# A change to a kernel

A Trainium2 kernel in raw Bass. Each change is traced through the code before it is run; then its result is given, and at the end why.

## The inputs

From the reference program:

~~~python
kernel_name = 'mk_xattn_ffn_d1_seqx_r4_42dba7'
~~~

The reference program's inputs, by name, type and shape:

~~~text
x: float32 [4, 512, 512]
ctx_2048: float32 [4, 512, 512]
L0_xattn_q_w: float32 [512, 2048]
L0_xattn_q_b: float32 [2048]
L0_xattn_k_w: float32 [512, 2048]
L0_xattn_k_b: float32 [2048]
L0_xattn_v_w: float32 [512, 2048]
L0_xattn_v_b: float32 [2048]
L0_xattn_ki_w: float32 [512, 2048]
L0_xattn_ki_b: float32 [2048]
L0_xattn_vi_w: float32 [512, 2048]
L0_xattn_vi_b: float32 [2048]
L0_xattn_o_w: float32 [2048, 512]
L0_xattn_o_b: float32 [512]
L0_xattn_nq_s: float32 [2048]
L0_xattn_nkt_s: float32 [2048]
L0_xattn_nki_s: float32 [2048]
L0_ffn_w1: float32 [1408, 512]
L0_ffn_w2: float32 [512, 1408]
L0_ffn_w3: float32 [1408, 512]
~~~

## The kernel

This version passes the check below. Parts that the changes do not touch are left out, as marked.

~~~python
from contextlib import ExitStack
import concourse.bass as bass
from concourse import mybir
ALU = mybir.AluOpType
ACT = mybir.ActivationFunctionType
F32 = mybir.dt.float32
F16 = mybir.dt.float16
BF16 = mybir.dt.bfloat16
U32 = mybir.dt.uint32
AX = mybir.AxisListType
RMAX = bass.bass_isa.ReduceOp.max
RADD = bass.bass_isa.ReduceOp.add
P = 128
NB, S, D = 4, 512, 512
H, DH = 16, 128
INNER = H * DH
N_IMG = 257
NT = S // P
NK = D // P
NC = 4
HC = H // NC
# ... lines 22 to 29 left out
TINY = 2.0 ** -40
EXP_MASK = 0x7F800000
W_NAMES = ["q", "k", "ki", "v", "vi", "o"]
WQ, WK, WKI, WV, WVI, WO = range(6)
V_QB, V_KB, V_KIB, V_VB, V_VIB, V_NQ, V_NKT, V_NKI = range(8)
def build(nc, x, ctx_in, q_w, q_b, k_w, k_b, v_w, v_b, ki_w, ki_b, vi_w, vi_b, o_w, o_b,
          nq_s, nkt_s, nki_s, w1, w2, w3, out):
    ctx = ExitStack()
    with ctx:
        def sb(name, shape, dt):
            return ctx.enter_context(nc.sbuf_tensor(name, shape, dt))
        def pb(name, shape, dt=F32):
            return ctx.enter_context(nc.psum_tensor(name, shape, dt))
        def sem(name):
            return ctx.enter_context(nc.semaphore(name))
# ... lines 45 to 47 left out
        qt = sb("qt", [P, 2, H, S], F16)
        kt = sb("kt", [P, 2, H, S], F16)
        vt = sb("vt", [P, 2, NT, INNER], F16)
        wa = sb("wa", [P, 2, 2, NK, 512], F16)
        wb = sb("wb", [P, 2, 2, NK, 512], F16)
# ... lines 53 to 60 left out
        otmp = sb("otmp", [P, 512], F32)
# ... lines 62 to 66 left out
        ob_row = sb("ob_row", [1, 512], F32)
        obb = sb("obb", [P, 512], F32)
        ident = sb("ident", [P, P], F32)
        ones = sb("ones", [P, P], F32)
# ... lines 71 to 73 left out
        par = sb("par", [P, 8, H], F32)
        bvo = sb("bvo", [P, H], F32)
        mx = sb("mx", [P, 24], F32)
        amx = sb("amx", [P, 24], F32)
        sw = sb("sw", [P, 6], F32)
        uw = sb("uw", [P, 6], F32)
        msc = sb("msc", [P, 3], F32)
        isc = sb("isc", [P, 3], F32)
        pfn = sb("pfn", [P, 3], F32)
        sc = sb("sc", [P, 24], F32)
# ... lines 84 to 90 stand in the diff
        lnm = sb("lnm", [P, TILES, 2], F32)
        lnf = sb("lnf", [P, 5, TILES], F32)
        rq = sb("rq", [P, 4, NT], F32)
        fmx = sb("fmx", [P, 6], F32)
        ffac = sb("ffac", [P, 3, TILES], F32)
        fhs = sb("fhs", [P, 2], F32)
        smax = sb("smax", [P, 8, 2], F32)
        snmax = sb("snmax", [P, 8, 2], F32)
        ssum = sb("ssum", [P, 8, 2], F32)
        srec = sb("srec", [P, 8, 2], F32)
        stage = [qt[:, :, :, :].bitcast(F32).rearrange("p a h s -> p (a h s)"),
# ... lines 102 to 129 left out
        f_d = otmp[:, :]
        psum = pb("psum", [P, 8, 512])
        bank = [psum[:, i, :] for i in range(8)]
        x_bank = [bank[5], bank[6], bank[7], bank[5]]
        s_bank, t_bank, o_bank = bank[0:4], bank[4:6], bank[6:8]
        s_const = sem("constants_made")
        s_identb = sem("bf16_identity_made")
        s_stage = [sem(f"stage{i}_loaded") for i in range(3)]
        s_raw32 = [sem(f"raw_chunk{i}_loaded") for i in range(2)]
# ... lines 139 to 144 stand in the diff
        s_rnd = sem("ffn_weight_rounded")
        s_whi = sem("weight_high_made")
        s_wlo = sem("weight_low_made")
        s_wst = [sem(f"split_chunk_of_w{n}_stored") for n in ("a0", "a1", "b0", "b1")]
# ... lines 149 to 165 left out
        s_wal = [sem(f"wa{j}_loaded") for j in range(2)]
        s_wbl = [sem(f"wb{j}_loaded") for j in range(2)]
        s_qk = sem("qk_tile_multiplied")
        s_qkt = sem("qk_tile_read")
        s_qks = sem("qk_square_made")
        s_qkh = sem("qk_high_made")
        s_qkl = sem("qk_low_made")
        s_acc = sem("squares_summed")
        s_accz = sem("accumulators_zeroed")
        s_ssq = sem("norms_multiplied")
        s_v = sem("v_tile_multiplied")
# ... lines 177 to 184 stand in the diff
        s_tmm = sem("probabilities_transposed")
        s_pth = sem("pt_high_made")
        s_ptl = sem("pt_low_made")
        s_pv = sem("values_multiplied")
# ... lines 189 to 194 stand in the diff
        s_mid = sem("x_mid_stored")
        s_fw = [sem(f"ffn_{n}_loaded") for n in ("gate", "up", "down")]
        s_xall = [sem("x_mid_of_batch_0_loaded"), sem("x_mid_of_other_batches_loaded")]
        s_lnk = sem("residual_statistics_kept")
# ... lines 199 to 203 left out
        s_fxr = sem("ffn_x_scaled_copy_made")
        s_fxq = sem("ffn_x_quantised")
        s_fxt = sem("ffn_x_transposed")
        s_fxe = sem("ffn_x_evacuated")
# ... lines 208 to 211 left out
        s_hq = sem("hidden_quantised")
        s_ht = sem("hidden_transposed")
        s_he = sem("hidden_evacuated")
# ... lines 215 to 217 left out
        s_fout = sem("ffn_out_stored")
# ... lines 219 to 230 left out
        def head(buf, part, h):
            return one(buf[:, part, bass.ds(h, 1), :])
        def rwait(eng, s, value):
            eng.wait_ge(s, value)
            eng.nop(nofuse=True)
# ... lines 236 to 243 stand in the diff
                  [(WVI, 0, 2), (WV, 0, 0)], [(WVI, 1, 3), (WV, 1, 1)],
                  [(WVI, 2, 2), (WV, 2, 0)], [(WVI, 3, 3), (WV, 3, 1)],
                  [(WO, 0, 0), (WO, 2, 2)], [(WO, 1, 1), (WO, 3, 3)]]
        ORDER = [e for group in SPLITS for e in group]
        def numbered(step):
            n0 = sum(len(g) for g in SPLITS[:step])
            return [(n0 + i,) + e for i, e in enumerate(SPLITS[step])]
        def made(w, c):
            return [e[:2] for e in ORDER].index((w, c)) + 1
        def slot_of(slot):
            return (wa, wb)[slot // 2][:, slot % 2]
        def chunks(eng, first, c0, c1):
            if first:
# ... lines 257 to 260 left out
        def slots(eng, first):
            for cc in chunks(eng, first, 0, 2):
                for j in range(2):
# ... lines 264 to 275 stand in the diff
                return None
            return gg, qq
        def pipeline(eng, slot):
            for g in (0, 1):
                for q in range(SLOTS):
                    slot(g, q)
            with eng.Fori(2, TURNS) as g:
                for q in range(SLOTS):
                    slot(g, q)
            for g in (TURNS, TURNS + 1):
                for q in range(SLOTS):
# ... lines 287 to 305 left out
        def _(sp):
            for v in range(8):
                sp.dma_start(par_rows[v * H:(v + 1) * H, :],
                             par_dram[v].rearrange("(h d) -> h d", h=H)).then_inc(s_par, 16)
            sp.dma_start(ob_row[0:1, :], o_b.rearrange("(a n) -> a n", a=1)).then_inc(s_obb, 16)
# ... lines 311 to 342 left out
            def first_batch():
                for n, (w, c, slot) in enumerate(ORDER):
                    sp.wait_ge(s_wlo, n + 1)
# ... lines 346 to 351 left out
                    if (w, c) == (WV, 1):
                        sp.wait_ge(s_qkl, 32 + CR4)
                        sp.wait_ge(s_acc, 32 + CR4)
# ... lines 355 to 359 left out
            def store_mid(b):
                rwait(sp, s_lnm, 8 * b + 8)
                sp.dma_start(x_mid[bass.ds(b, 1)].rearrange("b p t n -> (b p) t n"), xres[:, :, :])\
                  .then_inc(s_mid, 16)
            def batch(b, first, last):
                if first:
                    first_batch()
# ... lines 367 to 376 stand in the diff
                for c in range(NC):
                    if c < 2:
                        load(wb[:, c % 2], s_wbl[c % 2], WKI, c)
                    sp.wait_ge(s_qk, b * 32 + (c + 3) * HC)
                    if c >= 2:
                        load(wb[:, c % 2], s_wbl[c % 2], WKI, c)
                    load(wa[:, c % 2], s_wal[c % 2], WK, c)
                for c in range(NC):
                    if c < 2:
                        sp.wait_ge(s_qk, b * 32 + 16 + (c + 3) * HC)
                    else:
                        sp.wait_ge(s_v, b * 20 + (c - 1) * 5)
                    load(wb[:, c % 2], s_wbl[c % 2], WVI, c)
                    load(wa[:, c % 2], s_wal[c % 2], WV, c)
                    if c == 1 and not last:
                        sp.wait_ge(s_qkl, b * 32 + 32 + CR4)
                        rwait(sp, s_acc, b * 32 + 32 + CR4)
# ... lines 394 to 402 left out
            sp.wait_ge(s_vlo, 20 * NB + CR5)
            sp.dma_start(w1t, ffn_t[0, :, :]).then_inc(s_fw[0], 16)
            sp.wait_ge(s_pv, NB * H + CR2)
            sp.dma_start(xall_b[:, 0], x_mid_b[:, 0]).then_inc(s_xall[0], 16)
            sp.wait_ge(s_op, 4 * NB + CR4)
# ... lines 408 to 412 left out
            with sp.Fori(0, TILES) as t:
                rwait(sp, s_fy, t + 1 + CR1)
                sp.dma_start(out_view[bass.ds(t, 1)].rearrange("t p n -> (t p) n"), f_y).then_inc(s_fout, 16)
            sp.wait_ge(s_fout, 16 * TILES + 1)
        @block.gpsimd
        def _(pool):
            pool.memset(ident[:, :], 0.0).then_inc(s_const, 1)
            pool.memset(ones[:, :], 1.0).then_inc(s_const, 1)
            pool.memset(unmagic[:, :], -MAGIC).then_inc(s_identb, 1)
            pool.wait_ge(s_const, 2)
            pool.affine_select(out=ident[:, :], in_=ident[:, :], compare_op=ALU.not_equal, fill=1.0, base=0,
# ... lines 424 to 430 stand in the diff
                if kind == "f":
                    pool.wait_ge(s_mx, n + 2)
                    pool.partition_all_reduce(amx[:, w:w + 1], mx[:, w:w + 1], P, RADD).then_inc(s_amx, 1)
            def context_max(b):
                rwait(pool, s_cmx, b + 1)
                pool.partition_all_reduce(amx[:, 17:18], mx[:, 17:18], P, RMAX).then_inc(s_camx, 1)
            def batch(b, first, last):
                for ph, dst in ((0, qt), (1, kt)):
                    with pool.Fori(0, NC) as c:
                        for i in range(4):
                            n = b * 32 + ph * 16 + c * 4 + i
# ... lines 442 to 452 stand in the diff
                        rwait(pool, s_rec, b * 64 + gg * SLOTS + qq + 1)
                        pool.tensor_scalar(buf[:, qq, 0:N_IMG], buf[:, qq, 0:N_IMG], srec[:, qq, 0:1], SP_,
# ... lines 455 to 466 stand in the diff
            pool.partition_all_reduce(amx[:, 3:17], mx[:, 3:17], P, RMAX).then_inc(s_amx, 1)
            batches(pool, batch)
            def x_quant(t):
                rwait(pool, s_fa, (t + 1) * FA_PER)
                rwait(pool, s_fxq, t + CR1)
                pool.tensor_scalar(f_xr, f_x, fhs[:, 0:1], MAGIC, ALU.mult, ALU.add).then_inc(s_fxr, 1)
                rwait(pool, s_fxr, t * 2 + 1 + CR1)
                pool.tensor_scalar(f_xr, f_xr, MAGIC + 127.0, MAGIC - 128.0, ALU.min, ALU.max).then_inc(s_fxr, 1)
                rwait(pool, s_fxr, t * 2 + 2 + CR1)
                rwait(pool, s_fxe, t + CR1)
                pool.tensor_scalar(f_xq, f_xr, MAGIC, None, ALU.subtract).then_inc(s_fxq, 1)
            def final(t):
                rwait(pool, s_fyr, t + 1 + CR1)
                rwait(pool, s_fout, 16 * t + CR1)
                pool.tensor_tensor(f_y, f_d, xrow(t), ALU.add).then_inc(s_fy, 1)
# ... lines 482 to 485 left out
                    x_quant(t + 2)
            x_quant(0)
            x_quant(1)
# ... lines 489 to 495 stand in the diff
            m = 0
            for w in range(3):
                act.wait_ge(s_rnd, w + 1)
                if w:
                    act.wait_ge(s_ttr, 6 * w)
                act.activation(tern, stage[ITEMS.index(("f", w)) % 3][:, 0:NF * D], ACT.Identity,
                               bias=unmagic[:, 0:1]).then_inc(s_tern, 1)
# ... lines 503 to 505 left out
                for g, nb in enumerate(BLK):
                    act.wait_ge(s_ttr, m + 1)
                    src = bank[m % 2].bitcast(BF16)[:, 0:nb * P]
                    act.activation(wtr[:, col:col + nb * P], src, ACT.Copy).then_inc(s_tev, 1)
                    col += nb * P
                    m += 1
            def split_high(step):
                for n, w, c, slot in numbered(step):
# ... lines 514 to 517 left out
                    if step > 8:
                        act.wait_ge(s_v, (step - 8) * 5)
                    elif step:
                        act.wait_ge(s_qk, step * HC)
                    act.activation(slot_of(slot)[:, 0].rearrange("p k n -> p (k n)"), raw[n % 2],
                                   ACT.Identity, scale=sw[:, w:w + 1]).then_inc(s_whi, 1)
# ... lines 524 to 526 left out
            def x_high(b):
                for k in range(NK):
                    act.wait_ge(s_itr, b * 8 + k + 1)
                    act.activation(xt[:, 0, k, :], x_bank[k], ACT.Identity, scale=SX).then_inc(s_ihi, 1)
# ... lines 531 to 535 left out
            def batch(b, first, last):
# ... lines 537 to 541 left out
                for c in chunks(act, first, 0, NC):
                    for i in range(4):
# ... lines 544 to 547 left out
                        act.activation(bufa[:, i, :], bank[i], ACT.Identity,
                                       scale=avec[:, 0, bass.ds(h, 1)], bias=bvec[:, 0, bass.ds(h, 1)])\
                           .then_inc(s_qkt, 1)
                        rwait(act, s_acc, n + 1)
                        act.activation(bufb[:, i, :], bank[i], ACT.Square,
                                       scale=sc[:, 1:2], bias=par[:, V_QB, bass.ds(h, 1)])\
# ... lines 554 to 556 left out
                for c in chunks(act, first, 0, NC):
                    for i in range(4):
# ... lines 559 to 562 left out
                        act.activation(bufa[:, i, 0:N_IMG], bank[i][:, 0:N_IMG], ACT.Identity,
                                       scale=avec[:, 2, bass.ds(h, 1)], bias=bvec[:, 2, bass.ds(h, 1)])
                        act.activation(bufa[:, i, N_IMG:S], bank[i][:, N_IMG:S], ACT.Identity,
                                       scale=avec[:, 1, bass.ds(h, 1)], bias=bvec[:, 1, bass.ds(h, 1)])\
                           .then_inc(s_qkt, 1)
                        rwait(act, s_acc, n + 1)
                        act.activation(bufb[:, i, 0:N_IMG], bank[i][:, 0:N_IMG], ACT.Square,
                                       scale=sc[:, 3:4], bias=par[:, V_KIB, bass.ds(h, 1)])
                        act.activation(bufb[:, i, N_IMG:S], bank[i][:, N_IMG:S], ACT.Square,
                                       scale=sc[:, 2:3], bias=par[:, V_KB, bass.ds(h, 1)])\
                           .then_inc(s_qks, 1)
                    if first:
                        split_high(5 + c)
                for c in range(NC):
                    for i in range(5):
# ... lines 578 to 580 left out
                        if i == 4:
                            rwait(act, s_vlo, n - 1 + CR5)
                        cs = sc[0:rows, 5:6] if i in (2, 3) else sc[0:rows, 6:7]
                        act.activation(vt[0:rows, 0, t, c * 512:(c + 1) * 512], bank[i][0:rows, :],
                                       ACT.Identity, scale=cs).then_inc(s_vhi, 1)
                    if first:
                        split_high(9 + c)
                    if c == 0:
                        act.wait_ge(s_bch, b * CH_PER + CH_RQ)
                        act.activation(rq[:, 1, :], rq[:, 0, :], ACT.Sqrt).then_inc(s_sqn, 1)
                        act.wait_ge(s_bch, b * CH_PER + CH_RK)
                        act.activation(rtmp[:, 1, :], rtmp[:, 0, :], ACT.Sqrt).then_inc(s_sqn, 1)
                    if c == 1 and not last:
                        layernorm_root(b + 1)
                    if c == 2 and not last:
                        x_high(b + 1)
                if not last:
                    context_high(b + 1)
                if first:
                    act.wait_ge(s_wlo, len(ORDER))
                def slot(g, q):
                    at = tile_at(g, q, LAG_EXP)
# ... lines 603 to 609 stand in the diff
                                       bias=snmax[:, qq, 1:2], accum_out=ssum[:, qq, 1:2]).then_inc(s_exp, 1)
                    at = tile_at(g, q, LAG_T)
                    if at:
                        gg, qq = at
                        i, n = qq % NT, b * 64 + gg * SLOTS + qq
                        act.wait_ge(s_tmm, n + 1 + CR8)
                        if i == 0:
                            act.wait_ge(s_pv, b * H + gg * 2 + qq // NT + 1)
                        act.activation(pth[:, qq // NT, :, i * P:(i + 1) * P],
                                       t_bank[i % 2].rearrange("p (j s) -> p j s", j=NT), ACT.Copy)\
                           .then_inc(s_pth, 1)
# ... lines 621 to 634 stand in the diff
            context_high(0)
            batches(act, batch)
            act.wait_ge(s_lnf, 1)
            act.activation(lnf[:, 1, :], lnf[:, 0, :], ACT.Sqrt).then_inc(s_fsq, 1)
            def x_norm(t):
                rwait(act, s_fxr, 2 * t) if not isinstance(t, int) or t else None
                act.activation(f_x, xrow(t), ACT.Identity, scale=lnf[:, 1, bass.ds(t, 1)],
                               bias=lnf[:, 4, bass.ds(t, 1)]).then_inc(s_fxn, 1)
            def x_evac(t):
                act.wait_ge(s_fxt, t + 1)
                act.activation(f_xqt, bank[0].bitcast(BF16)[:, 0:512], ACT.Copy).then_inc(s_fxe, 1)
            def silu(t, f):
# ... lines 647 to 649 left out
                act.activation(f_sg[:, c0:c0 + n], bank[1 + 2 * (f % 2)][:, 0:n], ACT.Silu,
                               scale=ffac[:, 0, bass.ds(t, 1)]).then_inc(s_sil, 1)
            def h_quant(t):
                act.wait_ge(s_hr, t * 2 + 2 + CR1)
                act.activation(f_hq, f_h2, ACT.Identity, bias=unmagic[:, 0:1]).then_inc(s_hq, 1)
            def h_evac(t):
                for u, (c0, n) in enumerate(((0, 1024), (1024, F - 1024))):
                    act.wait_ge(s_ht, t * 2 + u + 1)
                    act.activation(f_hqt[:, c0:c0 + n], bank[5 + u].bitcast(BF16)[:, 0:n], ACT.Copy)\
                       .then_inc(s_he, 1)
# ... lines 660 to 675 left out
            def down_scaled(t):
                act.wait_ge(s_y, t + 1)
                rwait(act, s_fy, t + CR1)
                act.activation(f_d, bank[7], ACT.Copy, scale=ffac[:, 2, bass.ds(t, 1)]).then_inc(s_fyr, 1)
# ... lines 680 to 689 left out
        def _(dve):
            n_ch = [0]
            def step(ins):
# ... lines 693 to 699 stand in the diff
                kind, w = ITEMS[n]
                st = stage[n % 3]
                dve.wait_ge(s_stage[n % 3], 16 * (n // 3 + 1))
                if kind == "a":
# ... lines 704 to 707 left out
                dve.tensor_reduce(mx[:, w:w + 1], st, AX.X, ALU.add, apply_absolute_value=True).then_inc(s_mx, 1)
                dve.wait_ge(s_amx, w + 1)
                step(dve.tensor_scalar(msc[:, w:w + 1], amx[:, w:w + 1], 1.0 / (F * D), EPS_Q, ALU.mult, ALU.max))
                step(dve.reciprocal(isc[:, w:w + 1], msc[:, w:w + 1]))
                step(dve.tensor_scalar(st, st, isc[:, w:w + 1], MAGIC, ALU.mult, ALU.add))
# ... lines 713 to 719 stand in the diff
            step(dve.tensor_tensor(bvo[:, :], par[:, V_VB, :], par[:, V_VIB, :], ALU.add))
            for n in range(6):
                item(n)
            A = {n: amx[:, 3 + i:4 + i] for i, n in enumerate(W_NAMES)}
            B = lambda v: amx[:, 9 + v:10 + v]
            def chain(s, per, t):
                m = [0]
                def link(ins, wait=True):
                    m[0] += 1
                    ins.then_inc(s, 1)
                    if wait:
                        rwait(dve, s, t * per + m[0])
# ... lines 732 to 773 left out
            def split_low(step):
                for n, w, c, slot in numbered(step):
                    dve.wait_ge(s_whi, n + 1)
                    high, low = (slot_of(slot)[:, a].rearrange("p k n -> p (k n)") for a in range(2))
                    dve.scalar_tensor_tensor(out=low, in0=raw[n % 2], scalar=sw[:, w:w + 1], in1=high,
                                             op0=ALU.mult, op1=ALU.subtract).then_inc(s_wlo, 1)
            def batch(b, first, last):
# ... lines 781 to 795 left out
                link(dve.tensor_scalar(sc[:, 16:17], sc[:, 20:21], B(V_VIB), None, ALU.add))
                link(dve.tensor_scalar(sc[:, 12:17].bitcast(U32), sc[:, 12:17].bitcast(U32), EXP_MASK, None,
                                       ALU.bitwise_and))
                link(dve.scalar_tensor_tensor(out=sc[:, 12:15], in0=sc[:, 12:15], scalar=2.0 ** -13,
                                              in1=pfn[:, 0:3], op0=ALU.mult, op1=ALU.mult), False)
                link(dve.tensor_scalar(sc[:, 15:17], sc[:, 15:17], 2.0 ** -14, None, ALU.mult))
                link(dve.reciprocal(gsc[:, :], sc[:, 12:17]))
                for g in range(3):
                    link(dve.tensor_scalar(bvec[:, g, :], par[:, V_NQ + g, :], gsc[:, g:g + 1], None, ALU.mult),
                         wait=(g == 2))
                for g in range(3):
                    link(dve.tensor_scalar(avec[:, g, :], bvec[:, g, :], sc[:, 1 + g:2 + g], None, ALU.mult), False)
                for g in range(3):
                    link(dve.tensor_tensor(bvec[:, g, :], bvec[:, g, :], par[:, V_QB + g, :], ALU.mult), False)
# ... lines 810 to 816 stand in the diff
                assert m[0] == CH_SC, m[0]
                for ph, dst, acc in ((0, qt, acc_q), (1, kt, acc_k)):
                    for c in chunks(dve, first, 0, NC):
                        for i in range(4):
# ... lines 821 to 823 left out
                            dve.tensor_tensor(head(dst, 1, h), bufa[:, i, :], head(dst, 0, h), ALU.subtract)\
                               .then_inc(s_qkl, 1)
                            dve.wait_ge(s_qks, n + 1 + CR4)
                            dve.wait_ge(s_acc, n + CR4)
                            dve.tensor_tensor(acc[:, :], acc[:, :], bufb[:, i, :], ALU.add).then_inc(s_acc, 1)
                        if first:
# ... lines 830 to 855 left out
                for c in range(NC):
                    for i in range(5):
# ... lines 858 to 860 left out
                        cs = sc[0:rows, 5:6] if i in (2, 3) else sc[0:rows, 6:7]
                        high, low = (vt[0:rows, a, t, c * 512:(c + 1) * 512] for a in range(2))
                        dve.scalar_tensor_tensor(out=low, in0=bank[i][0:rows, :], scalar=cs, in1=high,
                                                 op0=ALU.mult, op1=ALU.subtract).then_inc(s_vlo, 1)
                    if first:
# ... lines 866 to 868 left out
                    if c == 1 and not last:
                        layernorm(b + 1)
                    if c == 2 and not last:
# ... lines 872 to 877 stand in the diff
                        gg, qq = at
                        i, n = qq % NT, b * 64 + gg * SLOTS + qq
                        dve.wait_ge(s_pth, n + 1)
# ... lines 881 to 886 stand in the diff
                        dve.wait_ge(s_exp, b * 64 + gg * SLOTS + qq + 1)
                        dve.reciprocal(srec[:, qq, :], ssum[:, qq, :]).then_inc(s_rec, 1)
                    at = tile_at(g, q, LAG_MAX)
                    if at:
                        gg, qq = at
                        i, n = qq % NT, b * 64 + gg * SLOTS + qq
                        dve.wait_ge(s_smm, n + 1)
                        rwait(dve, s_tmm, n + 1)
                        for k, (c0, c1) in enumerate(((0, N_IMG), (N_IMG, S))):
                            ins = dve.tensor_tensor_reduce(out=buf[:, qq, c0:c1], in0=s_bank[i][:, c0:c1],
                                                           in1=rkb[:, c0:c1], scale=rq[:, 2, i:i + 1],
# ... lines 898 to 905 stand in the diff
                    dve.wait_ge(s_op, b * 4 + i + 1 + CR4)
                    dve.scalar_tensor_tensor(out=xres[:, i, :], in0=s_bank[i], scalar=sc[:, 4:5],
                                             in1=xres[:, i, :], op0=ALU.mult, op1=ALU.add).then_inc(s_res, 1)
                for i in range(4):
                    rwait(dve, s_res, b * 4 + i + 1 + CR4)
# ... lines 911 to 915 left out
                dve.tensor_copy(lnm[:, bass.ds(b * NT, NT), :], lnag[:, :, :]).then_inc(s_lnk, 1)
# ... lines 917 to 923 left out
            step(dve.tensor_scalar(amx[:, 14:17], amx[:, 14:17], TINY, None, ALU.max))
            step(dve.tensor_scalar(pfn[:, :].bitcast(U32), amx[:, 14:17].bitcast(U32), EXP_MASK, None,
                                   ALU.bitwise_and))
            step(dve.tensor_scalar(amx[:, 3:9], amx[:, 3:9], TINY, None, ALU.max))
            step(dve.tensor_scalar(uw[:, :].bitcast(U32), amx[:, 3:9].bitcast(U32), EXP_MASK, None,
# ... lines 929 to 935 stand in the diff
            def lf(ins):
                nf[0] += 1
                ins.then_inc(s_lnf, 1)
                dve.wait_ge(s_lnf, nf[0])
            lf(dve.tensor_scalar(lnf[:, 0, :], lnm[:, :, 1], EPS_LN, None, ALU.add))
            dve.wait_ge(s_fsq, 1)
            lf(dve.reciprocal(lnf[:, 2, :], lnf[:, 1, :]))
            lf(dve.tensor_tensor(lnf[:, 3, :], lnf[:, 2, :], lnf[:, 2, :], ALU.mult))
            lf(dve.tensor_tensor(lnf[:, 3, :], lnf[:, 3, :], lnf[:, 0, :], ALU.mult))
            lf(dve.tensor_scalar(lnf[:, 3, :], lnf[:, 3, :], -0.5, 1.5, ALU.mult, ALU.add))
# ... lines 946 to 955 left out
            def x_scales(t):
                rwait(dve, s_fa, t * FA_PER + 2)
                dve.reciprocal(fhs[:, 0:1], fmx[:, 1:2]).then_inc(s_fa, 1)
                dve.tensor_scalar(ffac[:, 0:2, bass.ds(t, 1)].rearrange("p a b -> p (a b)"), msc[:, 0:2], fmx[:, 1:2],
                                  None, ALU.mult).then_inc(s_fa, 1)
            def hidden(t, f):
                c0, n = FCH[f]
                dve.wait_ge(s_sil, t * 3 + f + 1)
                rwait(dve, s_hr, 2 * t + CR1)
# ... lines 965 to 972 left out
            def h_scale(t):
# ... lines 974 to 981 left out
                rwait(dve, s_hq, t + CR1)
                dve.tensor_scalar(f_h2, f_h, fhs[:, 1:2], MAGIC, ALU.mult, ALU.add).then_inc(s_hr, 1)
                rwait(dve, s_hr, 2 * t + 1 + CR1)
# ... lines 985 to 1009 left out
        def _(pe):
            for s, n in ((s_tmm, CR8), (s_pv, CR2), (s_op, CR4)):
                pe.sem_inc(s, n)
# ... lines 1013 to 1020 stand in the diff
                pe.wait_ge(s_tern, w + 1)
                na = NF if w < 2 else NK
                tv = tern.rearrange("p (a n) -> p a n", a=na)
                blocks = [(a, k) for k in range(D // P) for a in range(NF)] if w < 2 else \
                         [(a, k) for k in range(NF) for a in range(NK)]
                at = 0
                for nb in BLK:
                    if m >= 2:
                        pe.wait_ge(s_tev, m - 1)
                    for q in range(nb):
                        a, k = blocks[at + q]
                        mm = pe.transpose(bank[m % 2].bitcast(BF16)[:, q * P:(q + 1) * P],
                                          tv[:, a, k * P:(k + 1) * P], identb[:, :])
                    mm.then_inc(s_ttr, 1)
# ... lines 1035 to 1037 left out
            def triple(dst, lh, ll, rh, rl, first, last):
                pe.matmul(dst, lh, rh, start=first, stop=False)
                pe.matmul(dst, lh, rl, start=False, stop=False)
                return pe.matmul(dst, ll, rh, start=False, stop=last)
            def project(dst, lhs, rhs):
                for k in range(NK):
                    mm = triple(dst, lhs(0, k), lhs(1, k), rhs(0, k), rhs(1, k), k == 0, k == NK - 1)
                return mm
            def transpose_x(b):
                pe.wait_ge(s_xn, 4 * b + 4)
                for k in range(NK):
                    if k == 3:
                        pe.wait_ge(s_ilo, 8 * b + 1)
                    for t in range(NT):
                        mm = pe.transpose(x_bank[k][:, t * P:(t + 1) * P], bufb[:, t, k * P:(k + 1) * P],
                                          ident[:, :])
                    mm.then_inc(s_itr, 1)
            def transpose_context(b):
                pe.wait_ge(s_cmx, b + 1)
                pe.wait_ge(s_ilo, 8 * b + 4)
                for k in range(NK):
                    for t in range(NT):
                        mm = pe.transpose(bank[4 + k][:, t * P:(t + 1) * P], bufa[:, t, k * P:(k + 1) * P],
                                          ident[:, :])
                    mm.then_inc(s_itr, 1)
            def output_tile(h, i, first, last):
                w = (wa, wb)[h // (2 * HC)][:, h // HC % 2]
                return triple(s_bank[i], qt[:, 0, h, i * P:(i + 1) * P], qt[:, 1, h, i * P:(i + 1) * P],
# ... lines 1066 to 1078 stand in the diff
                        mm.then_inc(s_qk, 1)
                for cc, j in slots(pe, first):
                    if first:
                        pe.wait_ge(s_wlo, max(made(WKI, cc * 2 + j), made(WK, cc * 2 + j)))
# ... lines 1083 to 1085 left out
                    for i in range(HC):
                        pe.wait_ge(s_qks, b * 32 + 16 + (cc * 2 + j) * 4 + i + 1)
                        project(bank[i][:, 0:N_IMG], lambda a, k: wb[:, j, a, k, i * P:(i + 1) * P],
                                lambda a, k: ct[:, a, k, 0:N_IMG])
                        mm = project(bank[i][:, N_IMG:S], lambda a, k: wa[:, j, a, k, i * P:(i + 1) * P],
                                     lambda a, k: ct[:, a, k, N_IMG:S])
                        mm.then_inc(s_qk, 1)
                pe.wait_ge(s_acc, b * 32 + 16 + CR4)
                for i in range(NT):
                    mm = pe.matmul(bank[5][:, i:i + 1], acc_q[:, i * P:(i + 1) * P], ones[:, 0:1],
                                   start=True, stop=True)
                mm.then_inc(s_ssq, 1)
                rwait(pe, s_qks, b * 32 + 32 + CR4)
                for c in range(NC):
                    cc, j = c // 2, c % 2
                    if first:
                        pe.wait_ge(s_wlo, max(made(WVI, c), made(WV, c)))
# ... lines 1103 to 1105 left out
                    for i in range(5):
                        pe.wait_ge(s_vlo, b * 20 + c * 5 + i + 1)
                        w = wa if i in (2, 3) else wb
                        cols = slice(i * P, (i + 1) * P) if i < 4 else slice(N_IMG - 1, N_IMG)
                        mm = project(bank[i][0:cols.stop - cols.start, :], lambda a, k: ct[:, a, k, cols],
                                     lambda a, k: w[:, j, a, k, :])
                        mm.then_inc(s_v, 1)
                    if c == 0:
                        pe.wait_ge(s_acc, b * 32 + 32 + CR4)
                        pe.matmul(bank[7], ones[:, :], acc_k[:, :], start=True, stop=True).then_inc(s_ssq, 1)
                    if c == 2 and not last:
                        pe.wait_ge(s_bch, b * CH_PER + CH_RK)
                        transpose_x(b + 1)
# ... lines 1119 to 1129 stand in the diff
                    at = tile_at(g, q, LAG_T)
                    if at:
                        gg, qq = at
                        i, n = qq % NT, b * 64 + gg * SLOTS + qq
                        if isinstance(g, int) and g == 0 and qq == 0 and not last:
                            pe.wait_ge(s_ilo, 8 * b + 16)
                        pe.wait_ge(s_pn, n + 1)
                        pe.wait_ge(s_ptl, n + 1)
                        for j in range(NT):
                            mm = pe.transpose(t_bank[i % 2][:, j * P:(j + 1) * P], buf[:, qq, j * P:(j + 1) * P],
                                              ident[:, :])
                        mm.then_inc(s_tmm, 1)
                    at = tile_at(g, q, LAG_PV)
                    if at and at[1] % NT < 2:
# ... lines 1144 to 1150 stand in the diff
                                        j == 0, j == NT - 1)
                        if half == 1:
                            mm.then_inc(s_pv, 1)
                    if isinstance(g, int) and g == TURNS and q < 7:
                        if q == 0:
                            for j in range(2):
                                if first:
                                    pe.wait_ge(s_wlo, len(ORDER))
# ... lines 1159 to 1172 stand in the diff
                            mm.then_inc(s_op, 1)
            pe.wait_ge(s_ch, PAR_STEPS)
            transpose_x(0)
            transpose_context(0)
# ... lines 1177 to 1179 left out
            def x_turn(t):
                pe.wait_ge(s_fxq, t + 1 + CR1)
                pe.wait_ge(s_fxe, t + CR1)
                for k in range(NK):
                    mm = pe.transpose(bank[0].bitcast(BF16)[:, k * P:(k + 1) * P], f_xq[:, k * P:(k + 1) * P],
                                      identb[:, :])
                mm.then_inc(s_fxt, 1)
            def gate_up(t):
                pe.wait_ge(s_fxe, t + 1 + CR1)
                for f, (c0, n) in enumerate(FCH):
                    pe.wait_ge(s_h, t * 3 + f // 2 + CR3)
                    for u, w in enumerate((w1t, w3t)):
                        for k in range(NK):
                            mm = pe.matmul(bank[1 + u + 2 * (f % 2)][:, 0:n], f_xqt[:, k * P:(k + 1) * P],
                                           w[:, k * F + c0:k * F + c0 + n], start=(k == 0), stop=(k == NK - 1))
                    mm.then_inc(s_gu, 1)
            def h_turn(t):
                pe.wait_ge(s_hq, t + 1 + CR1)
                pe.wait_ge(s_he, 2 * t + CR1)
                for u, (k0, k1) in enumerate(((0, 8), (8, NF))):
                    for k in range(k0, k1):
                        mm = pe.transpose(bank[5 + u].bitcast(BF16)[:, (k - k0) * P:(k - k0 + 1) * P],
                                          f_hq[:, k * P:(k + 1) * P], identb[:, :])
                    mm.then_inc(s_ht, 1)
            def down(t):
                pe.wait_ge(s_fw[2], 16)
                pe.wait_ge(s_he, 2 * t + 2 + CR1)
                pe.wait_ge(s_fyr, t + CR1)
                for k in range(NF):
                    mm = pe.matmul(bank[7], f_hqt[:, k * P:(k + 1) * P], w2t[:, k * D:(k + 1) * D],
# ... lines 1210 to 1243 left out
~~~

## The check

Each version is built for the chip and then run in the instruction-level simulator with its race detector on. The run must end, and the outputs must be finite and agree with the reference within bounds. A version can fail by a data race, a semaphore race, a deadlock, NaN or inf, wrong values, a read of memory that it has not written, or a refusal by the build. The simulator fills memory that was never written with NaN and refuses most reads of bytes that still belong to an earlier tile.

## Change 1, to the kernel above

~~~diff
--- before.py
+++ after.py
@@ -84,7 +84,8 @@
         gsc = sb("gsc", [P, 5], F32)
         avec = sb("avec", [P, 3, H], F32)
         bvec = sb("bvec", [P, 3, H], F32)
-        bov = sb("bov", [P, H], F32)
+        bvs = sb("bvs", [P, 2, H], F16)
+        bsc = sb("bsc", [P, 4], F32)
         lnst = sb("lnst", [P, NT, 6], F32)
         lnag = sb("lnag", [P, NT, 2], F32)
         lnr = sb("lnr", [P, 4, NT], F32)
@@ -139,6 +140,7 @@
         s_par = sem("parameter_rows_loaded")
         s_part = sem("parameters_transposed")
         s_obb = sem("o_bias_loaded")
+        s_obm = sem("o_bias_multiplied")
         s_mx = sem("partition_maxima_made")
         s_amx = sem("maxima_reduced")
         s_ch = sem("prologue_vector_steps")
@@ -177,8 +179,8 @@
         s_vhi = sem("v_high_made")
         s_vlo = sem("v_low_made")
         s_smm = sem("scores_multiplied")
-        s_rdy = sem("scores_scaled")
-        s_raw = sem("raw_maximum_made")
+        s_rdy = sem("maxima_negated")
+        s_raw = sem("maxima_made")
         s_exp = sem("exponentials_made")
         s_rec = sem("sums_inverted")
         s_pn = sem("probabilities_normalised")
@@ -189,6 +191,7 @@
         s_ohi = sem("o_high_made")
         s_olo = sem("o_low_made")
         s_op = sem("output_multiplied")
+        s_of = sem("o_w_chunk_in_wa_used")
         s_xob = sem("x_plus_bias_made")
         s_res = sem("residual_made")
         s_lnm = sem("residual_statistics_steps")
@@ -236,8 +239,9 @@
         BLK = [8] * 5 + [4]
         ITEMS = [("f", 0), ("a", WQ), ("f", 1), ("a", WK), ("f", 2), ("a", WKI), ("a", WV), ("a", WVI), ("a", WO)]
         N_ITEM = len(ITEMS)
-        SW_STEPS = 18
-        PAR_STEPS = 2
+        SW_STEPS = 17
+        BVS_STEPS = SW_STEPS + 7
+        PAR_STEPS = 1
         SPLITS = [[(WQ, 0, 0), (WQ, 1, 1)], [(WQ, 2, 0), (WKI, 0, 2)], [(WQ, 3, 1), (WKI, 1, 3)],
                   [(WK, 0, 0)], [(WK, 1, 1)],
                   [(WKI, 2, 2), (WK, 2, 0)], [(WKI, 3, 3), (WK, 3, 1)],
@@ -264,12 +268,12 @@
                     yield cc, j
         CR8, CR5, CR4, CR3, CR2, CR1 = 8, 5, 4, 3, 2, 1
         LCH_VAR, LCH_CS, LCH_PER = 9, 13, 18
-        CH_SC, CH_RQ, CH_RK, CH_PER = 33, 34, 35, 47
+        CH_SC, CH_RQ, CH_RK, CH_PER = 32, 33, 34, 46
         FA_PER, FC_PER, LNF_STEPS = 4, 7, 7
         SLOTS = 2 * NT
         TURNS = H // 2
         LAG_MAX, LAG_EXP, LAG_NORM, LAG_T, LAG_LOW = 1, 2, 3, 5, 6
-        LAG_PV, LAG_O, LAG_OLOW = 10, 12, 14
+        LAG_PV, LAG_O, LAG_OLOW = 10, 12, 13
         def tile_at(g, q, lag):
             gg, qq = g - (1 if q < lag else 0) - (1 if q + SLOTS < lag else 0), (q - lag) % SLOTS
             if isinstance(g, int) and not 0 <= gg < TURNS:
@@ -367,10 +371,11 @@
                     return
                 for c in range(NC):
                     if c < 2:
-                        sp.wait_ge(s_op, 4 * b + CR4)
+                        sp.wait_ge(s_of, 2 * b + c - 1)
                     else:
                         sp.wait_ge(s_qk, b * 32 + (c - 1) * HC)
                     load(wa[:, c % 2], s_wal[c % 2], WQ, c)
+                sp.wait_ge(s_op, 4 * b + CR4)
                 rwait(sp, s_mid, 16 * b + CR1)
                 sp.dma_start(xres[:, :, :], x_view[bass.ds(b, 1)].rearrange("b p t n -> (b p) t n"))\
                   .then_inc(s_xres, 16)
@@ -424,7 +429,7 @@
                                pattern=[[-1, P]], channel_multiplier=1).then_inc(s_const, 1)
             pool.wait_ge(s_const, 3)
             pool.tensor_copy(identb[:, :], ident[:, :]).then_inc(s_identb, 1)
-            for s, n in ((s_mid, CR1), (s_fout, CR1), (s_olo, CR1), (s_fxr, CR1), (s_fxq, CR1),
+            for s, n in ((s_mid, CR1), (s_fout, CR1), (s_fxr, CR1), (s_fxq, CR1),
                          (s_fy, CR1)):
                 pool.sem_inc(s, n)
             for n, (kind, w) in enumerate(ITEMS):
@@ -442,11 +447,18 @@
                             rwait(pool, s_qkt, n + 1)
                             pool.tensor_copy(head(dst, 0, c * 4 + i), bufa[:, i, :]).then_inc(s_qkh, 1)
                 rwait(pool, s_xres, 16 * b + 16)
+                if first:
+                    pool.wait_ge(s_obb, 16 + 2)
                 for t in range(NT):
                     pool.tensor_tensor(xres[:, t, :], xres[:, t, :], obb[:, :], ALU.add).then_inc(s_xob, 1)
                 if not last:
                     context_max(b + 1)
                 def slot(g, q):
+                    at = tile_at(g, q, LAG_MAX)
+                    if at:
+                        gg, qq = at
+                        rwait(pool, s_raw, b * 64 + gg * SLOTS + qq + 1 + CR4)
+                        pool.tensor_scalar(snmax[:, qq, :], smax[:, qq, :], -1.0, None, ALU.mult).then_inc(s_rdy, 1)
                     at = tile_at(g, q, LAG_NORM)
                     if at:
                         gg, qq = at
@@ -455,12 +467,6 @@
                                            ALU.mult, ALU.mult)
                         pool.tensor_scalar(buf[:, qq, N_IMG:S], buf[:, qq, N_IMG:S], srec[:, qq, 1:2], SP_,
                                            ALU.mult, ALU.mult).then_inc(s_pn, 1)
-                    at = tile_at(g, q, LAG_OLOW)
-                    if at and at[1] % NT == 0:
-                        h = at[0] * 2 + at[1] // NT
-                        rwait(pool, s_ohi, b * H + h + 1 + CR2)
-                        pool.tensor_tensor(head(qt, 1, h), otmp[:, :], head(qt, 0, h), ALU.subtract)\
-                            .then_inc(s_olo, 1)
                 pipeline(pool, slot)
             context_max(0)
             pool.wait_ge(s_mx, N_ITEM + 1)
@@ -489,7 +495,7 @@
             ffn_tiles(pool, body)
         @block.scalar
         def _(act):
-            for s, n in ((s_qks, CR4), (s_ohi, CR2), (s_fxe, CR1), (s_he, CR1), (s_hq, CR1),
+            for s, n in ((s_qks, CR4), (s_fxe, CR1), (s_he, CR1), (s_hq, CR1),
                          (s_fyr, CR1)):
                 act.sem_inc(s, n)
             act.wait_ge(s_identb, 2)
@@ -603,7 +609,7 @@
                     if at:
                         gg, qq = at
                         n = b * 64 + gg * SLOTS + qq
-                        act.wait_ge(s_rdy, n + 1 + CR4)
+                        act.wait_ge(s_rdy, n + 1)
                         act.activation(buf[:, qq, 0:N_IMG], buf[:, qq, 0:N_IMG], ACT.Exp,
                                        bias=snmax[:, qq, 0:1], accum_out=ssum[:, qq, 0:1])
                         act.activation(buf[:, qq, N_IMG:S], buf[:, qq, N_IMG:S], ACT.Exp,
@@ -621,14 +627,9 @@
                     at = tile_at(g, q, LAG_O)
                     if at and at[1] % NT == 0:
                         h = at[0] * 2 + at[1] // NT
-                        act.wait_ge(s_pv, b * H + h + 1 + CR2)
-                        rwait(act, s_olo, b * H + h + CR1)
-                        act.activation(otmp[:, :], o_bank[at[1] // NT], ACT.Identity, scale=sc[:, 7:8],
-                                       bias=bov[:, bass.ds(h, 1)])
-                    if at and at[1] % NT == 1:
-                        h = at[0] * 2 + at[1] // NT
-                        act.activation(head(qt, 0, h), o_bank[at[1] // NT], ACT.Identity, scale=sc[:, 7:8],
-                                       bias=bov[:, bass.ds(h, 1)]).then_inc(s_ohi, 1)
+                        rwait(act, s_pv, b * H + h + 1 + CR2)
+                        act.activation(head(qt, 0, h), o_bank[at[1] // NT], ACT.Copy, scale=sc[:, 7:8])\
+                           .then_inc(s_ohi, 1)
                 pipeline(act, slot)
             layernorm_root(0)
             x_high(0)
@@ -693,7 +694,7 @@
                 n_ch[0] += 1
                 ins.then_inc(s_ch, 1)
                 dve.wait_ge(s_ch, n_ch[0])
-            for s, n in ((s_qkl, CR4), (s_acc, CR4), (s_vlo, CR5), (s_rdy, CR4), (s_ptl, CR2), (s_res, CR4),
+            for s, n in ((s_qkl, CR4), (s_acc, CR4), (s_vlo, CR5), (s_raw, CR4), (s_olo, CR2), (s_ptl, CR2), (s_res, CR4),
                          (s_h, CR3), (s_hr, CR1)):
                 dve.sem_inc(s, n)
             def item(n):
@@ -713,7 +714,6 @@
                 dve.tensor_scalar(st, st, MAGIC + 1.0, MAGIC - 1.0, ALU.min, ALU.max).then_inc(s_rnd, 1)
             dve.wait_ge(s_part, 1)
             step(dve.tensor_copy(par[:, :, :], bank[7][:, 0:P].rearrange("p (v h) -> p v h", v=8)))
-            step(dve.tensor_copy(obb[:, :], bank[6]))
             assert n_ch[0] == PAR_STEPS
             dve.tensor_reduce(mx[:, 9:17], par[:, :, :], AX.X, ALU.max, apply_absolute_value=True)\
                .then_inc(s_mx, 1)
@@ -810,7 +810,6 @@
                 link(dve.tensor_scalar(sc[:, 5:6], sc[:, 10:11], gsc[:, 3:4], None, ALU.mult), False)
                 link(dve.tensor_scalar(sc[:, 6:7], sc[:, 11:12], gsc[:, 3:4], None, ALU.mult), False)
                 link(dve.tensor_scalar(sc[:, 7:8], sc[:, 15:16], gsc[:, 4:5], 1.0 / SP_, ALU.mult, ALU.mult), False)
-                link(dve.tensor_scalar(bov[:, :], bvo[:, :], gsc[:, 4:5], None, ALU.mult), False)
                 link(dve.tensor_scalar(sc[:, 4:5], uw[:, WO:WO + 1], sc[:, 16:17], None, ALU.mult), False)
                 link(dve.memset(acc_q[:, :], 0.0), False)
                 link(dve.memset(acc_k[:, :], 0.0))
@@ -872,6 +871,13 @@
                         x_low(b + 1)
                 if not last:
                     context_low(b + 1)
+                if first:
+                    dve.wait_ge(s_obb, 16)
+                    dve.wait_ge(s_obm, 1)
+                    dve.scalar_tensor_tensor(out=ob_row[0:1, :], in0=bank[0][0:1, :], scalar=bsc[0:1, 2:3],
+                                             in1=ob_row[0:1, :], op0=ALU.mult, op1=ALU.add).then_inc(s_obb, 1)
+                    dve.wait_ge(s_obm, 2)
+                    dve.tensor_copy(obb[:, :], bank[0]).then_inc(s_obb, 1)
                 def slot(g, q):
                     at = tile_at(g, q, LAG_LOW)
                     if at:
@@ -881,6 +887,13 @@
                         dve.tensor_tensor(ptl[:, qq // NT, :, i * P:(i + 1) * P],
                                           t_bank[i % 2].rearrange("p (j s) -> p j s", j=NT),
                                           pth[:, qq // NT, :, i * P:(i + 1) * P], ALU.subtract).then_inc(s_ptl, 1)
+                    at = tile_at(g, q, LAG_OLOW)
+                    if at and at[1] % NT == 0:
+                        h = at[0] * 2 + at[1] // NT
+                        dve.wait_ge(s_ohi, b * H + h + 1)
+                        dve.scalar_tensor_tensor(out=head(qt, 1, h), in0=o_bank[at[1] // NT], scalar=sc[:, 7:8],
+                                                 in1=head(qt, 0, h), op0=ALU.mult, op1=ALU.subtract)\
+                           .then_inc(s_olo, 1)
                     at = tile_at(g, q, LAG_NORM)
                     if at:
                         gg, qq = at
@@ -898,8 +911,6 @@
                                                            scalar=-3.0e38, op0=ALU.mult, op1=ALU.max,
                                                            accum_out=smax[:, qq, k:k + 1])
                         ins.then_inc(s_raw, 1)
-                        dve.wait_ge(s_raw, n + 1)
-                        dve.tensor_scalar(snmax[:, qq, :], smax[:, qq, :], -1.0, None, ALU.mult).then_inc(s_rdy, 1)
                 pipeline(dve, slot)
                 dve.wait_ge(s_xob, 4 * b + 4)
                 for i in range(4):
@@ -929,7 +940,16 @@
                                    ALU.bitwise_and))
             step(dve.tensor_scalar(uw[:, :], uw[:, :], 2.0 ** -14, None, ALU.mult))
             step(dve.reciprocal(sw[:, :], uw[:, :]))
-            assert n_ch[0] == SW_STEPS
+            step(dve.tensor_scalar(bsc[:, 0:1], amx[:, 12:13], amx[:, 13:14], TINY, ALU.add, ALU.max))
+            step(dve.tensor_scalar(bsc[:, 0:1].bitcast(U32), bsc[:, 0:1].bitcast(U32), EXP_MASK, None,
+                                   ALU.bitwise_and))
+            step(dve.tensor_scalar(bsc[:, 0:1], bsc[:, 0:1], 2.0 ** -13, None, ALU.mult))
+            step(dve.reciprocal(bsc[:, 1:2], bsc[:, 0:1]))
+            step(dve.tensor_scalar(bvs[:, 0, :], bvo[:, :], bsc[:, 1:2], None, ALU.mult))
+            step(dve.scalar_tensor_tensor(out=bvs[:, 1, :], in0=bvo[:, :], scalar=bsc[:, 1:2], in1=bvs[:, 0, :],
+                                          op0=ALU.mult, op1=ALU.subtract))
+            step(dve.tensor_scalar(bsc[:, 2:3], uw[:, WO:WO + 1], bsc[:, 0:1], None, ALU.mult))
+            assert n_ch[0] == BVS_STEPS
             batches(dve, batch)
             nf = [0]
             dve.wait_ge(s_lnk, NB)
@@ -1013,8 +1033,6 @@
             pe.wait_ge(s_const, 3)
             pe.wait_ge(s_identb, 2)
             pe.wait_ge(s_par, 16 * 8)
-            pe.wait_ge(s_obb, 16)
-            pe.matmul(bank[6], ones[0:1, :], ob_row[0:1, :], start=True, stop=True)
             pe.transpose(bank[7][:, 0:P], par_rows[:, :], ident[:, :]).then_inc(s_part, 1)
             m = 0
             for w in range(3):
@@ -1066,13 +1084,13 @@
                               w[:, 0, h % HC, :], w[:, 1, h % HC, :], first, last)
             def batch(b, first, last):
                 rwait(pe, s_ilo, 8 * b + 8)
-                rwait(pe, s_res, 4 * b + CR4)
                 for cc, j in slots(pe, first):
                     if first:
                         pe.wait_ge(s_wlo, made(WQ, cc * 2 + j))
                     else:
                         pe.wait_ge(s_wal[j], ((b - 1) * 7 + cc + 1) * 16)
                     for i in range(HC):
+                        pe.wait_ge(s_res, 4 * b + i + 1)
                         pe.wait_ge(s_qks, b * 32 + (cc * 2 + j) * 4 + i + 1)
                         mm = project(bank[i], lambda a, k: wa[:, j, a, k, i * P:(i + 1) * P],
                                      lambda a, k: xt[:, a, k, :])
@@ -1119,11 +1137,22 @@
                 rwait(pe, s_vlo, b * 20 + 20 + CR5)
                 if not last:
                     transpose_context(b + 1)
+                if first:
+                    pe.wait_ge(s_ch, BVS_STEPS)
+                    for h in range(H):
+                        pe.wait_ge(s_wlo, made(WO, h // HC))
+                        w = (wa, wb)[h // (2 * HC)][:, h // HC % 2]
+                        mm = triple(bank[0][0:1, :], bvs[:, 0, h:h + 1], bvs[:, 1, h:h + 1], w[:, 0, h % HC, :],
+                                    w[:, 1, h % HC, :], h == 0, h == H - 1)
+                    mm.then_inc(s_obm, 1)
+                    pe.wait_ge(s_obb, 16 + 1)
+                    pe.matmul(bank[0], ones[0:1, :], ob_row[0:1, :], start=True, stop=True).then_inc(s_obm, 1)
+                    pe.wait_ge(s_obb, 16 + 2)
                 def slot(g, q):
                     at = tile_at(g, q, 0)
                     if at:
                         i, n, h = q % NT, b * 64 + g * SLOTS + q, g * 2 + q // NT
-                        rwait(pe, s_rdy, n + 1)
+                        rwait(pe, s_raw, n + 1)
                         query = lambda a: one(qt[:, a, bass.ds(h, 1), i * P:(i + 1) * P])
                         triple(s_bank[i], query(0), query(1), head(kt, 0, h), head(kt, 1, h), True, True)\
                             .then_inc(s_smm, 1)
@@ -1144,7 +1173,7 @@
                         half, par_, h = at[1] % NT, at[1] // NT, at[0] * 2 + at[1] // NT
                         if half == 0:
                             pe.wait_ge(s_ptl, (b * H + h) * 4 + 4 + CR2)
-                            rwait(pe, s_ohi, b * H + h + 1)
+                            rwait(pe, s_olo, b * H + h + 1)
                         for j in (2 * half, 2 * half + 1):
                             v = lambda a: vt[:, a, j, bass.ds(h * DH, DH)]
                             mm = triple(o_bank[par_], v(0), v(1), pth[:, par_, j, :], ptl[:, par_, j, :],
@@ -1159,14 +1188,16 @@
                                 else:
                                     pe.wait_ge(s_wal[j], ((b - 1) * 7 + 7) * 16)
                                     pe.wait_ge(s_wbl[j], ((b - 1) * 5 + 5) * 16)
-                            pe.wait_ge(s_rdy, b * 64 + 64 + CR4)
-                        pe.wait_ge(s_olo, b * H + 2 * q + 2 + CR1)
+                            pe.wait_ge(s_raw, b * 64 + 64 + CR4)
+                        pe.wait_ge(s_olo, b * H + 2 * q + 2 + CR2)
                         for h in (2 * q, 2 * q + 1):
                             for i in range(NT):
-                                output_tile(h, i, h == 0, False)
+                                mm = output_tile(h, i, h == 0, False)
+                            if h in (HC - 1, 2 * HC - 1):
+                                mm.then_inc(s_of, 1)
                 pipeline(pe, slot)
                 for h in (H - 2, H - 1):
-                    pe.wait_ge(s_olo, b * H + h + 1 + CR1)
+                    pe.wait_ge(s_olo, b * H + h + 1 + CR2)
                     for i in range(NT):
                         mm = output_tile(h, i, False, h == H - 1)
                         if h == H - 1:
~~~

### Trace

1. The hunks in order.
 - Tiles: `bov` is dropped; `bvs` (F16 [P,2,H]) and `bsc` (F32 [P,4]) are added.
 - Semaphores: `s_obm` and `s_of` are new; `s_rdy` and `s_raw` are renamed.
 - Constants: `SW_STEPS` 17, `BVS_STEPS` 24, `PAR_STEPS` 1; `CH_*` each down by one; `LAG_OLOW` 13.
 - SP: WQ loads wait on `s_of`, and the `s_op` wait moves to before the `xres` load.
 - Pool: the `s_olo` credit goes; `pool.wait_ge(s_obb, 16 + 2)` is added in the first batch; pool now negates the maxima; the o-low subtraction leaves pool.
 - ACT: the `s_ohi` credit goes; one Copy writes o-high; exp waits `s_rdy` at n+1.
 - DVE: credits on `s_raw` and `s_olo`; the early `obb` copy and the `bov` link go; a bias block is added before the pipeline; o-low is made here; seven prologue steps are added.
 - PE: the early `obb` matmul goes; `s_res` is waited per tile; a bias product is formed in bank 0; waits change to `s_raw` and `s_olo`; `s_of` is incremented.

2. Step counts. Before the change, 18 = par copy, `obb` copy, `bvo`, nine item steps and six closing steps. Without the `obb` copy it is 17. The new `bsc`/`bvs` lines are seven, giving 24. `CH_SC` loses exactly the `bov` link. Asserts hold.

3. Scales of `bvs`. `amx[:, 12:13]` and `amx[:, 13:14]` are `B(V_VB)` and `B(V_VIB)`, so their sum bounds |bvo|. Masking to a power of two and multiplying by 2^-13 keeps `bvs` below 2^14, which fits F16. `bsc[:, 2:3]` is `uw[WO]` times `bsc[:, 0:1]`, undoing both scales. `w[:, 0, h % HC, :]` is indexed as in `output_tile`. The arithmetic agrees with adding bvo·W_o to the output bias.

4. Does SP overwrite WO in `wa` too early? `sp.wait_ge(s_of, 2 * b + c - 1)` runs only for b ≥ 1, since the first batch has its own branch. At b=1, c=0 it waits for 1, and at c=1 for 2. PE increments after heads 3 and 7 of the previous batch, the last readers of `wa[:, 0]` and `wa[:, 1]`. `wb` stays behind the moved `s_op` wait. Closed.

5. `s_res` per tile. With credit 4, the value 4b+i+1 means tile i of batch b-1 was read from `s_bank[i]`. The write to `bank[i]` follows. Closed.

6. Maxima. `s_raw` has credit 4, so PE's `rwait(pe, s_raw, n + 1)` means tile n-4 was reduced. Pool waits n+1+4, which is tile n itself, then increments `s_rdy`; ACT waits n+1 without credit. Could pool overwrite `snmax` while exp of n-8 reads it? DVE's reduce of n follows `rwait(dve, s_tmm, n + 1)`, credit 8, so tile n-8 was already transposed, hence exponentiated. DVE's later write of `smax` follows the same chain. The new pool operation touches only SBUF. Closed.

7. O split. For h=0: PE finishes PV at slot 11, ACT copies at slot 12, DVE subtracts at slot 13 after `dve.wait_ge(s_ohi, b * H + h + 1)`. PE's PV for h=2 waits `s_olo` at 3, which with credit 2 is head 0 done. The last head's low lands at slot 60+13=73, inside the 80 slots. Scores of head h are read before its `qt` is overwritten, through `s_pv`. Closed.

8. Bias handshake in bank 0. PE writes `bank[0][0:1, :]` after `s_vlo` reaches 20+CR5, so the V tiles in bank 0 have been read. DVE waits `s_obm` 1, updates `ob_row` and raises `s_obb` to 17; PE then multiplies into bank 0, raising `s_obm` to 2; DVE copies to `obb`, making 18; PE waits 18 before the scores. The DMA's 16 precede DVE's ones because DVE first waits for 16. No race between these two engines.

9. Who else waits for 18? Pool, in `batch(0)`:
 `pool.wait_ge(s_obb, 16 + 2)`, then the four `xres` adds, then `context_max(b + 1)`. So pool's `partition_all_reduce(amx[:, 17:18], ...)` for batch 1, with its `s_camx` increment, now stands behind the o bias. Formerly `obb` was ready from the prologue and pool went straight on.

10. Does anything before the 18th increment need that maximum? DVE's bias block comes after the V loop and after `context_low(b + 1)`. At c == 1 of the V loop DVE runs `layernorm(b + 1)`; ACT later runs `context_high(b + 1)`. The bodies and the `s_camx` wait are left out. The printed constants are `LCH_VAR, LCH_CS, LCH_PER = 9, 13, 18`: four steps between the variance and "CS", as many as a clamp, mask, multiply and reciprocal take for a power-of-two scale, inside the layernorm chain. The context is unnormalised (x has the constant `SX`), and `amx[:, 17:18]` is its only printed maximum over partitions, so its high/low split for batch 1 needs that value.

11. The cycle for b=0. Pool waits for `s_obb` = 18. DVE makes 18 only after `layernorm(1)` and `context_low(1)`. Those need the context scale of batch 1, so `s_camx` = 2. Pool issues that only after 18. If only ACT's `context_high(1)` held the wait, DVE's `context_low(1)` would still need the high part, and the cycle would remain. It escapes only if `s_camx` is consumed after the pipeline, which would leave the split done before the bias block without its scale. PE gets no further than `s_obm` or the context transposes; no schedule helps, since pool's program is in order.

12. Weighing. Steps 2 to 8 close; the remaining fault is the pool wait placed ahead of `context_max(1)`, met in the first batch on every schedule. The one reservation is that the consumer of `s_camx` is unprinted. The forecast is a hang.

Verdict before the run: it deadlocks (chance of passing: 13 in 100).

### Result

The version deadlocked.

~~~text
DeadlockException: Deadlock detected!
simulate(): machine quiescent with 43 timeline(s) still parked — deadlock:
  core 0 I-152: parked on SemWait { wait: SyncWait { sync_type: semaphore, id: 116, ant_name: Some("weight_low_made"), wait_mode: sem_ge_imm, wait_value: Some(21), wait_reg: None }, receive_overhead_ns: 0 }
  core 0 I-2083: parked on SemWait { wait: SyncWait { sync_type: semaphore, id: 152, ant_name: Some("v_low_made"), wait_mode: sem_ge_imm, wait_value: Some(18), wait_reg: None }, receive_overhead_ns: 4 }
  core 0 I-4307: parked on SemWait { wait: SyncWait { sync_type: semaphore, id: 129, ant_name: Some("context_maximum_reduced"), wait_mode: sem_ge_imm, wait_value: Some(2), wait_reg: None }, receive_overhead_ns: 11 }
  core 0 I-497: parked on SemWait { wait: SyncWait { sync_type: semaphore, id: 109, ant_name: Some("o_bias_loaded"), wait_mode: sem_ge_imm, wait_value: Some(18), wait_reg: None }, receive_overhead_ns: 35 }
  core 0 I-7854: parked on SemWait { wait: SyncWait { sync_type: semaphore, id: 134, ant_name: Some("x_normalised"), wait_mode: sem_ge_imm, wait_value: Some(8), wait_reg: None }, receive_overhead_ns: 29 }
[cut]
~~~

## Trying a fix

Steps 9 and 11 found this: pool is parked on `o_bias_loaded` 18, ahead of the `context_max(1)` that would raise `context_maximum_reduced` to the awaited 2. A repair must reduce that maximum before the bias wait, while the adds into `xres` stay behind it.

~~~diff
--- before.py
+++ after.py
@@ -448,10 +448,10 @@
                             pool.tensor_copy(head(dst, 0, c * 4 + i), bufa[:, i, :]).then_inc(s_qkh, 1)
                 rwait(pool, s_xres, 16 * b + 16)
+                if not last:
+                    context_max(b + 1)
                 if first:
                     pool.wait_ge(s_obb, 16 + 2)
                 for t in range(NT):
                     pool.tensor_tensor(xres[:, t, :], xres[:, t, :], obb[:, :], ALU.add).then_inc(s_xob, 1)
-                if not last:
-                    context_max(b + 1)
                 def slot(g, q):
                     at = tile_at(g, q, LAG_MAX)
~~~

Pool now supplies the maximum before it waits for 18, so DVE can finish the next batch's preparation and reach the bias block. The adds still follow the bias, and the only printed wait on `s_xob` comes after DVE's pipeline. An unprinted wait on `s_xob` could form a new cycle, and the bias product and the output split have not run yet, so a hidden fault may show. Passing is the likelier end. Chance of passing: 80 in 100.

The patched version passed the check.

The pass confirms that moving `context_max(b + 1)` ahead of the bias wait ends the deadlock; the patched version was not run on a chip. It cures the fault and keeps all that the change set out to do. It gives up only the order in which Pool issued the adds before the next maximum. No cycle through an unprinted wait on `s_xob` showed.

## Why change 1 failed

A wait on an in-order engine also holds back everything queued behind it, so nothing behind it may be needed for the awaited increment. The rule comes from the code, and the message confirms it.

In the passing kernel `context_max` stood in the same place, but `obb` was copied in the prologue and Pool had no `s_obb` wait.

The Trainium skill's page on debugging hangs names unsatisfiable semaphore waits as a cause, so a chip would hang too (not run).

The trace in hindsight. The forecast was right, and steps 9 to 11 decided it.

Step 10 rested on unprinted bodies and inferred the consumer of `s_camx` from `LCH_VAR, LCH_CS, LCH_PER = 9, 13, 18`. The parked wait on the context maximum settles that doubt: something before the 18th increment needs it. The other parked values place the stop likely in `layernorm(1)`. Step 11's bound on PE holds; PE stopped earlier, likely in `transpose_x(1)`. The trace named no second fault. The counts 24, 73 and 80 recount correctly, and the patched version passed with the lines of steps 2 to 8 unchanged.

To carry over. When a change adds a wait to an engine, or moves the awaited increment later, list everything queued behind that wait on the same engine, and check that none of it is needed, directly or through another engine, before the awaited increment.
